# A change to a kernel

A Trainium2 kernel in raw Bass. Each change is traced through the code before it is run; then its result is given, and at the end why.

## The inputs

From the reference program:

~~~python
kernel_name = 'mk_seq_preln_d1_jaxref_r8_657a26'
~~~

The reference program's inputs, by name, type and shape:

~~~text
L0_attn_x: float32 [1, 2048, 128]
L0_attn_wq: float32 [128, 128]
L0_attn_bq: float32 [128]
L0_attn_wk: float32 [128, 128]
L0_attn_bk: float32 [128]
L0_attn_wv: float32 [128, 128]
L0_attn_bv: float32 [128]
L0_attn_wo: float32 [128, 128]
L0_attn_bo: float32 [128]
L0_attn_wqi: float32 [64, 128]
L0_attn_bqi: float32 [64]
L0_attn_wki: float32 [64, 128]
L0_attn_bki: float32 [64]
L0_ffn_ln1_w: float32 [128]
L0_ffn_ln1_b: float32 [128]
L0_ffn_w_qkv: float32 [128, 384]
L0_ffn_w_proj: float32 [128, 128]
L0_ffn_ln2_w: float32 [128]
L0_ffn_ln2_b: float32 [128]
L0_ffn_gate_w: float32 [128, 8]
L0_ffn_gate_b: float32 [8]
L0_ffn_w1: float32 [8, 128, 512]
L0_ffn_w2: float32 [8, 512, 128]
~~~

## The kernel

This version passes the check below. Parts that the changes do not touch are left out, as marked.

~~~python
from contextlib import ExitStack
import concourse.bass as bass
from concourse import mybir
F32 = mybir.dt.float32
BF16 = mybir.dt.bfloat16
I32 = mybir.dt.int32
ALU = mybir.AluOpType
ACT = mybir.ActivationFunctionType
AX_X = mybir.AxisListType.X
P = 128
S = 2048
D = 128
H = 16
DH = D // H
WORK = 64
ASSOC = S - WORK
TOPK = 64
IDX = 64
E = 8
HID = 4 * D
EPS = 1e-5
SCALE = float(DH) ** -0.5
QG = 512
GROUPS = S // QG
TPG = QG // P
TILES = S // P
PASSES = 2
PAIRS = H // 2
PPP = PAIRS // PASSES
STEPS = TILES * PPP
GSTEPS = PASSES * STEPS
SLOTS = 6
KQ = SLOTS * DH
KROWS = KQ + 3
VW = DH + 1
Q_PART = (0, 0, 0, 1, 1, 2)
K_PART = (0, 1, 2, 0, 1, 0)
SLOT_TILES = TILES + E
LOADS = 4
TPL = SLOT_TILES // LOADS
NONE = TILES // 2
MASK = 2.0 ** 117
TAKEN = -3.0e38
KEPT = 3.0e38
STRIPES = 64
TIE = 2.0 ** -100
SHIFT = (0.0, 48.0)
LIMIT = (72.0, 116.0)
ROUNDS = TOPK // 8
COPIES = -(-ASSOC // QG)
PIECES = COPIES + STRIPES // 8 + ROUNDS + 1
FIRST_PIECE = 22
TAIL_OUTPUTS = (5, 6, 8, 10)
TAIL_TRANSPOSE = 13
TAIL_PROJECT = 16
TAIL_END = 19
def piece_at(s):
    k = s - FIRST_PIECE
    return divmod(k, PIECES) if 0 <= k < TPG * PIECES else None
CHECK_STEP = 114
CAREFUL_STEP = 121
KEYS_AHEAD = 4
POOL_QUERIES = 192
def selects(g, s):
    return g < GROUPS - 1 and FIRST_PIECE <= s < FIRST_PIECE + TPG * PIECES
assert FIRST_PIECE % 2 == 0 and TPG * PIECES % 2 == 0
VECTOR_MASKED = [sum(not selects(n // GSTEPS, n % GSTEPS) for n in range(m)) for m in range(GROUPS * GSTEPS + 1)]
def vector_masked(g, s):
    return VECTOR_MASKED[GSTEPS * g + s]
def third_pair_free(n):
    G, s = divmod(n, GSTEPS)
    if G % GROUPS and s <= TAIL_END:
        return False
    if G < GROUPS - 1 and s >= FIRST_PIECE - 1:
        k = s - FIRST_PIECE
        return (0 <= k < TPG * PIECES and COPIES < k % PIECES < PIECES - 1 or
                TPG * PIECES <= k <= CHECK_STEP - FIRST_PIECE or s > CAREFUL_STEP)
    return True
def place_scores():
    last, banks, before = {0: None, 1: None, 2: None}, [], []
    for n in range(2 * GROUPS * GSTEPS):
        allowed = (0, 1, 2) if third_pair_free(n) else (0, 1)
        b = min(allowed, key=lambda i: -1 if last[i] is None else last[i])
        banks.append(b)
        before.append(last[b])
        last[b] = n
    return banks, before
BANKS, LAST_IN_BANKS = place_scores()
def last_in_third(n):
    return max((m for m in range(max(0, n - 64), n) if BANKS[m] == 2), default=None)
def build(nc, in_, out):
    ctx = ExitStack()
    with ctx:
        def sb(name, shape, dt):
            return ctx.enter_context(nc.sbuf_tensor(name, shape, dt))
        def ps(name, shape, dt):
            return ctx.enter_context(nc.psum_tensor(name, shape, dt))
        def sem(name):
            return ctx.enter_context(nc.semaphore(name))
        x = sb("x", [P, TILES, D], F32)
        xT = sb("xT", [P, S], F32)
        Qs = sb("Qs", [P, 2, S], BF16)
        Ks = sb("Ks", [P, 2, S], BF16)
        KA = sb("KA", [P, PAIRS, S], BF16)
        QA = sb("QA", [P, H, QG], BF16)
        VA = sb("VA", [P, TILES, H, VW], F32)
        Pb = sb("Pb", [P, 4, 2 * QG], F32)
        MT = sb("MT", [P, 2, TILES, QG], BF16)
        Mq = sb("Mq", [P, 2, S], BF16)
        sw = sb("sw", [P, ASSOC], F32)
        tie = sb("tie", [P, S], F32)
        kiT = sb("kiT", [IDX, S], F32)
        qiT = sb("qiT", [IDX, S], F32)
        OT = sb("OT", [P, PASSES, 2, QG], F32)
        msc = sw[0:H, 0:2 * QG].rearrange("p (a n) -> p a n", a=2)
        Ms = sw[0:H, 2 * QG:2 * QG + 3 * QG // 2].bitcast(BF16).rearrange("p (a n) -> p a n", a=3)
        att = sb("att", [P, TPG, D], F32)
        attT = sb("attT", [P, QG], F32)
        mx = sb("mx", [P, TILES, H], F32)
        ngm = sb("ngm", [P, TILES, H], F32)
        nq = sb("nq", [P, TILES, H], F32)
        ok = sb("ok", [P, TILES, H], F32)
        mv = sb("mv", [P, TILES, 2], F32)
        st = sb("st", [P, TILES, 6], F32)
        ve = sb("ve", [P, TILES], F32)
        rs = sb("rs", [P, TILES], F32)
        rt = sb("rt", [P, TILES], F32)
        mhalf = sb("mhalf", [P, TILES], F32)
        top8 = sb("top8", [P, 8], F32)
        last8 = sb("last8", [P, TPG, 2, 8], F32)
        eighth = sb("eighth", [P, 2, TPG], F32)
        cand = sb("cand", [P, STRIPES * 8], F32)
        cm = sb("cm", [P, 4], F32)
        ck = sb("ck", [P, 3, TPG], F32)
        keep = sb("keep", [P, KEYS_AHEAD, QG], BF16)
        rec = sb("rec", [P, 2, H], F32)
        kn = sb("kn", [H, GROUPS], F32)
        kd = sb("kd", [H, 2 + H], F32)
        fl = sb("fl", [P, 4], F32)
        fli = sb("fli", [1, GROUPS + 1], I32)
        ident = sb("ident", [P, P], F32)
        identb = sb("identb", [P, P], BF16)
        ones = sb("ones", [H, P], F32)
        hmask = sb("hmask", [P, H], F32)
        w_q = sb("w_q", [P, 2, D], F32)
        w_k = sb("w_k", [P, 2, D], F32)
        w_v = sb("w_v", [P, 2, D], F32)
        w_o = sb("w_o", [P, 2, D], F32)
        w_i = sb("w_i", [P, 2, IDX], F32)
        colb = sb("colb", [P, 8], F32)
        bv = sb("bv", [P, D], F32)
        bo = sb("bo", [P, D], F32)
        gw = sb("gw", [P, E], F32)
        gb = sb("gb", [P, E], F32)
        rank = sb("rank", [P, E], F32)
        Lo = Mq
        y = tie[:, :].rearrange("p (t d) -> p t d", d=D)
        mtflat = MT[:, :, :, :].rearrange("p a b c -> p (a b c)")
        Kbd = mtflat[:, 0:2 * H * WORK].rearrange("p (a h n) -> p a h n", a=2, h=H)
        sqq = Pb[:, 0, 0:QG]
        sqk = Pb[:, 0, QG:2 * QG]
        qf = Pb[:, 1, 0:QG]
        qr = Pb[:, 1, QG:2 * QG]
        kf = Pb[:, 2, 0:QG]
        kr = Pb[:, 2, QG:2 * QG]
        w1 = mtflat[:, 0:2 * E * HID].bitcast(F32).rearrange("p (e h) -> p e h", e=E)
        w2 = mtflat[:, 2 * E * HID:4 * E * HID].bitcast(F32).rearrange("p (e c d) -> p e c d", e=E, c=4)
        hT = Pb[:, 0, :].rearrange("p (a n) -> p a n", a=2)
        kaflat = KA[:, :, :].rearrange("p a b -> p (a b)").bitcast(F32)
        expert_regions = [0]
        def over_keys(n):
            first = expert_regions[0]
            expert_regions[0] += n
            return kaflat[:, first:first + n]
        xs = over_keys(SLOT_TILES * D).rearrange("p (j d) -> p j d", d=D)
        ys = over_keys(SLOT_TILES * D).rearrange("p (j d) -> p j d", d=D)
        w1s = over_keys(2 * HID).rearrange("p (a h) -> p a h", a=2)
        w2s = over_keys(2 * HID).rearrange("p (a h) -> p a h", a=2)
        gathered = QA[:, :, :].rearrange("p a b -> p (a b)").bitcast(F32)[:, 0:S].rearrange("p (t d) -> p t d", d=D)
        xsT = attT[:, 0:2 * P].rearrange("p (a n) -> p a n", a=2)
        mqflat = Mq[:, :, :].rearrange("p a b -> p (a b)").bitcast(F32)
        routing_regions = [0]
        def over_masks(*shape):
            first, n = routing_regions[0], 1
            for m in shape:
                n *= m
            routing_regions[0] += n
            flat = mqflat[:, first:first + n]
            return flat if len(shape) == 1 else flat.rearrange("p (a b) -> p a b", a=shape[0])
        zeros = over_masks(D)
        before = over_masks(P)
        ones_all = over_masks(P)
        full = over_masks(TILES)
        slot = over_masks(SLOT_TILES)
        earlier = over_masks(E, E)
        lg = over_masks(TILES, E)
        l1 = over_masks(TILES, E)
        lm = over_masks(TILES)
        oh = over_masks(TILES, E)
        sums = over_masks(2, (NONE + TILES) * E).rearrange("p a (t e) -> p a t e", e=E)
        in_expert = over_masks(E)
        begun = over_masks(E, TILES)
        tiles_of = over_masks(E)
        products = over_masks(E, E)
        first_of = over_masks(E)
        end_of = over_masks(E)
        past = over_masks(SLOT_TILES, E)
        expert_f = over_masks(SLOT_TILES)
        expert_i = over_masks(SLOT_TILES).bitcast(I32)
        place_f = over_masks(TILES)
        place_i = over_masks(TILES).bitcast(I32)
        acc = attT[:, :].rearrange("p (t d) -> p t d", d=D)
        qm = attT[:, :].bitcast(BF16)[:, 0:2 * P].rearrange("p (a n) -> p a n", a=2)
        cs = att[:, :, :].rearrange("p t d -> p (t d)")
        Sp = ps("Sp", [P, 4, QG], F32)
        Po = ps("Po", [P, 2, QG], F32)
        X = ps("X", [P, 2, QG], F32)
        def pair(n):
            return X[:, :, :] if BANKS[n] == 2 else Sp[:, 2 * BANKS[n]:2 * BANKS[n] + 2, :]
        qd = [nc.dram_tensor(f"q_rows{a}", [D, SLOTS, S], BF16).ap() for a in range(2)]
        kd_ = [nc.dram_tensor(f"k_rows{a}", [D, SLOTS, S], BF16).ap() for a in range(2)]
        md = [nc.dram_tensor(f"shift_rows{a}", [3, H, S], BF16).ap() for a in range(2)]
        xs_rows = nc.dram_tensor("sorted_tokens", [SLOT_TILES * P, D], F32).ap()
        ys_rows = nc.dram_tensor("sorted_results", [SLOT_TILES * P, D], F32).ap()
        s_x = [sem(f"tokens_loaded{g}") for g in range(GROUPS)]
        s_w = sem("weights_loaded")
        s_moe_w = sem("expert_weights_loaded_and_slots_cleared")
        s_const = sem("constants_ready")
        s_id0 = sem("identity_zeroed")
        s_id = sem("identity_ready")
        s_init = sem("vector_init_done")
        s_ones = sem("operands_filled")
        s_var = sem("variance_ready")
        s_pow = sem("rsqrt_guess_ready")
        s_xg = sem("normalised_tiles_ready")
        s_xt_ps = sem("tiles_transposed")
        s_xT = sem("xT_ready")
        s_q_ps = sem("q_projected")
        s_k_ps = sem("k_projected")
        s_v_ps = sem("v_projected")
        s_i_ps = sem("index_projected")
        s_qf = sem("q_float_ready")
        s_kf = sem("k_float_ready")
        s_qs = sem("q_parts_ready")
        s_ks = sem("k_parts_ready")
        s_va = sem("values_ready")
        s_iT = sem("index_rows_ready")
        s_sqq = sem("q_squares_ready")
# ... lines 249 to 307 left out
        class Careful:
            def __init__(self, n):
                if n < GROUPS:
                    self.selection(n)
                self.q = sem(f"c{n}_head_q_ready")
                self.sc = sem(f"c{n}_scores_ready")
                self.red = sem(f"c{n}_chunk_max_taken")
                self.mx = sem(f"c{n}_head_max_taken")
                self.ngm = sem(f"c{n}_shift_ready")
                self.m_ps = sem(f"c{n}_shift_transposed")
                self.ms = sem(f"c{n}_shift_parts_ready")
                self.md = sem(f"c{n}_shift_rows_stored")
                self.chain = sem(f"c{n}_vector_chain")
            def selection(self, n):
                self.idx_ps = sem(f"c{n}_index_scores_ready")
                self.idx = sem(f"c{n}_index_scores_copied")
                self.mq = sem(f"c{n}_mask_ready")
                self.mt = sem(f"c{n}_mask_transposed")
                self.add = sem(f"c{n}_scores_masked")
# ... lines 327 to 329 left out
        def _(sp):
# ... lines 331 to 347 left out
            def store_parts(a):
                for part, slots, dram, done in ((Ks, K_PART, kd_[a], s_kd), (Qs, Q_PART, qd[a], s_qd)):
                    sp.wait_ge(s_ks if part is Ks else s_qs, GROUPS * (a + 1))
                    for slot in range(SLOTS):
                        src = part[:, slots[slot], :] if slots[slot] < 2 else Lo[:, int(part is Ks), :]
                        sp.dma_start(dram[:, slot, :], src).then_inc(done, 16)
            def load_k(a):
                sp.wait_ge(s_kd, 16 * SLOTS * (a + 1))
                if a:
                    sp.wait_ge(s_qk, GROUPS * GSTEPS)
                else:
                    sp.wait_ge(s_ones, 4)
                rows = kd_[a].rearrange("(j hx d) s n -> hx (d s) j n", hx=2, d=DH)
                for hx in range(2):
                    sp.dma_start(KA[64 * hx:64 * hx + KQ, :, :], rows[hx]).then_inc(s_ka, 16)
            def store_shifts(a):
                for g in range(GROUPS):
                    sp.wait_ge(s_ms, GROUPS * a + g + 1)
                    sp.dma_start(md[a].rearrange("s h n -> h s n")[:, :, g * QG:(g + 1) * QG], Ms
                                 ).then_inc(s_md, 16)
# ... lines 368 to 383 left out
            def transpose_mask(t):
                sp.wait_ge(s_mq, t + 1)
                g, tt = divmod(t, TPG)
                if g >= 2 and tt == 0:
                    sp.wait_ge(s_qk, GSTEPS * (g - 1))
                    sp.wait_ge(s_vm, vector_masked(g - 2, GSTEPS))
                    sp.wait_ge(s_keep, (g - 1) * GSTEPS // PPP)
                sp.dma_start_transpose(MT[:, g % 2, :, tt * P:(tt + 1) * P], Mq[:, t % 2, :]
                                       ).then_inc(s_mt[t % 2], 16)
            def careful(a, groups, c):
                if a == 0:
# ... lines 395 to 397 left out
                    for tt in range(TPG):
                        sp.wait_ge(c.mq, tt + 1)
                        sp.dma_start_transpose(MT[:, g % 2, :, tt * P:(tt + 1) * P], Mq[:, tt % 2, :]
                                               ).then_inc(c.mt, 16)
# ... lines 402 to 532 left out
        def _(act):
            def prologue(a):
                for g in range(GROUPS):
                    G = GROUPS * a + g
# ... lines 537 to 555 left out
            def attention(a):
                for G in range(GROUPS * a, GROUPS * (a + 1)):
                    for s in range(GSTEPS):
                        n = GSTEPS * G + s
                        act.wait_ge(s_qk, n + 1)
                        if n >= 4:
                            act.wait_ge(s_pv, (n - 4) // 2 + 1)
                        nc.scalar.activation(Pb[:, n % 4, :], pair(n), ACT.Exp).then_inc(s_exp, 1)
# ... lines 564 to 572 left out
            def scale_tile(j):
                act.wait_ge(s_xsT_ps, j + 1)
                if j >= 2:
                    act.wait_ge(s_h_ps, j - 1)
                nc.scalar.activation(xsT[:, j % 2, :], X[:, j % 2, 0:P], ACT.Identity, scale=colb[:, 6:7],
                                     bias=colb[:, 7:8]).then_inc(s_xsT, 1)
# ... lines 579 to 587 left out
        def _(pe):
            mm = nc.tensor.matmul
            def transpose_tiles(G):
                pe.wait_ge(s_xg, G + 1)
                if G:
                    pe.wait_ge(s_xT, G)
                for tt in range(TPG):
                    last = nc.tensor.transpose(X[:, 0, tt * P:(tt + 1) * P], att[:, tt, :], ident[:, :])
                last.then_inc(s_xt_ps, 1)
                pe.wait_ge(s_xT, G + 1)
            def prologue(a):
                if a:
                    pe.wait_ge(s_res, GROUPS)
                for g in range(GROUPS):
                    G = GROUPS * a + g
# ... lines 603 to 651 left out
                for g in range(GROUPS):
                    G = GROUPS * a + g
# ... lines 654 to 663 left out
            def third_pair_read(n):
                if last_in_third(n) is not None:
                    pe.wait_ge(s_exp, last_in_third(n) + 1)
            def index_chunk(t, c):
                i = 4 * t + c
                w = min(QG, ASSOC - c * QG)
                if i >= 2:
                    pe.wait_ge(s_idx, i - 1)
                mm(X[:, c % 2, 0:w], qiT[:, t * P:(t + 1) * P], kiT[:, c * QG:c * QG + w], start=True, stop=True
                   ).then_inc(s_idx_ps, 1)
            def check_selection(g):
                pe.wait_ge(s_cok, g + 1)
                nc.tensor.transpose(X[0:1, 1, 0:P], fl[:, 2:3], ident[:, :]).then_inc(s_cok_ps, 1)
            def exact_max(i, t, c):
                with pe.Fori(0, H) as h:
                    pe.wait_ge(c.q, h + (i * H + 1))
                    for ch in range(4):
                        if ch >= 2:
                            pe.wait_ge(c.red, h * 4 + (4 * i * H + ch - 1))
                        for n, (qp, kp) in enumerate(((0, 0), (0, 1), (1, 0))):
                            last = mm(X[:, ch % 2, :], qm[:, qp, :], Ks[:, kp, ch * QG:(ch + 1) * QG],
                                      start=(n == 0), stop=(n == 2), skip_group_check=True)
                        last.then_inc(c.sc, 1)
# ... lines 687 to 711 left out
            def care_for(g):
                pe.wait_ge(s_cflag, g + 1)
                fine = pe.value_load(fli[0:1, g:g + 1], min_val=0, max_val=1)
                with pe.If(fine == 0):
                    careful(0, [g], care[g])
# ... lines 717 to 754 left out
            def tail_outputs(G, tt):
                pe.wait_ge(s_po, 4 * (G + 1))
                if tt >= 2:
                    pe.wait_ge(s_att, TPG * G + tt - 1)
                for i in range(4):
                    last = nc.tensor.transpose(X[:, tt % 2, i * P:(i + 1) * P],
                                               OT[:, i // 2, i % 2, tt * P:(tt + 1) * P], ident[:, :])
                last.then_inc(s_ot_ps, 1)
            def tail_transpose(G):
                pe.wait_ge(s_att, TPG * (G + 1))
                for tt in range(TPG):
                    last = nc.tensor.transpose(X[:, 0, tt * P:(tt + 1) * P], att[:, tt, :], ident[:, :])
                last.then_inc(s_attT_ps, 1)
            def tail_project(G):
                pe.wait_ge(s_attT, G + 1)
                for tt in range(TPG):
                    last = mm(X[:, 1, tt * P:(tt + 1) * P], attT[:, tt * P:(tt + 1) * P], w_o[:, G // GROUPS, :],
                              start=True, stop=True)
                last.then_inc(s_wo_ps, 1)
# ... lines 774 to 778 left out
                def products(s):
                    if s >= 4:
                        weighted_values(G, s - 3)
                    elif g:
                        weighted_values(G - 1, GSTEPS + s - 3)
# ... lines 784 to 814 left out
            def attention(a):
# ... lines 816 to 825 left out
                G = GROUPS * (a + 1) - 1
# ... lines 827 to 868 left out
            def transpose_slots(j):
                if j % TPL == 0:
                    pe.wait_ge(s_x[j // TPL], 32)
                if j >= 2:
                    pe.wait_ge(s_xsT, j - 1)
                nc.tensor.transpose(X[:, j % 2, 0:P], xs[:, j, :], ident[:, :]).then_inc(s_xsT_ps, 1)
            def hidden(j):
                pe.wait_ge(s_xsT, j + 1)
                pe.wait_ge(s_w1s, j + 1)
                if j >= 2:
                    pe.wait_ge(s_h, j - 1)
                for c in range(4):
                    last = mm(Sp[:, j % 2, c * P:(c + 1) * P], w1s[:, j % 2, c * P:(c + 1) * P], xsT[:, j % 2, :],
                              start=True, stop=True)
                last.then_inc(s_h_ps, 1)
            def output(j):
                pe.wait_ge(s_h, j + 1)
                pe.wait_ge(s_w2s, j + 1)
                if j >= 2:
                    pe.wait_ge(s_ys, j - 1)
                for c in range(4):
                    last = mm(Po[:, j % 2, 0:D], hT[:, j % 2, c * P:(c + 1) * P], w2s[:, j % 2, c * D:(c + 1) * D],
                              start=(c == 0), stop=(c == 3), skip_group_check=True)
                last.then_inc(s_y_ps, 1)
# ... lines 893 to 902 left out
        def _(dve):
            v = nc.vector
            def chain(done):
                count = [0]
                def link(ins):
                    count[0] += 1
                    ins.then_inc(done, 1)
                    dve.wait_ge(done, count[0])
                return link
            link = chain(s_chain)
            def statistics(src, n, first=0):
                for t in range(first, TILES):
                    if n == 0 and t % TPG == 0:
                        dve.wait_ge(s_x[t // TPG], 16)
                    last = v.bn_stats(st[:, t, :], src[:, t, :])
                link(last)
                for t in range(TILES):
                    last = v.bn_aggr(mv[:, t, :], st[:, t, :])
                link(last)
                v.tensor_scalar(ve[:, :], mv[:, :, 1], EPS, None, ALU.add).then_inc(s_var, 1)
                dve.wait_ge(s_var, n + 1)
                dve.wait_ge(s_pow, n + 1)
                link(v.tensor_tensor(rt[:, :], rs[:, :], rs[:, :], ALU.mult))
                link(v.tensor_tensor(rt[:, :], rt[:, :], ve[:, :], ALU.mult))
                link(v.tensor_scalar(rt[:, :], rt[:, :], -0.5, 1.5, ALU.mult, ALU.add))
                link(v.tensor_tensor(rs[:, :], rs[:, :], rt[:, :], ALU.mult))
            def normalise(dst, src, t):
                return v.tensor_scalar(dst, src[:, t, :], mv[:, t, 0:1], rs[:, t:t + 1], ALU.subtract, ALU.mult)
            def tiles_for_transpose(src, G):
                if G:
                    dve.wait_ge(s_xt_ps, G)
                for tt in range(TPG):
                    last = normalise(att[:, tt, :], src, (G % GROUPS) * TPG + tt)
                last.then_inc(s_xg, 1)
            def split(full, rest, high, middle, low, link=link):
                link(v.tensor_copy(high, full))
                link(v.tensor_tensor(rest, full, high, ALU.subtract))
                link(v.tensor_copy(middle, rest))
                return v.tensor_tensor(low, rest, middle, ALU.subtract)
            def prologue(a, src):
                if a:
                    dve.wait_ge(s_attT_ps, GROUPS)
                    dve.wait_ge(s_qd, 16 * SLOTS)
                    dve.wait_ge(s_kd, 16 * SLOTS)
                    dve.wait_ge(s_mt[0], 16 * TILES // 2)
                    dve.wait_ge(s_mt[1], 16 * TILES // 2)
                tiles_for_transpose(src, GROUPS * a)
                for g in range(GROUPS):
                    G = GROUPS * a + g
                    cols = slice(g * QG, (g + 1) * QG)
                    if g + 1 < GROUPS:
                        tiles_for_transpose(src, G + 1)
                    dve.wait_ge(s_q_ps, G + 1)
                    if G:
                        dve.wait_ge(s_sqq, G)
                    if a == 0:
                        v.tensor_scalar(qf, Sp[:, 0, :], colb[:, 0:1], SCALE, ALU.add, ALU.mult).then_inc(s_qf, 1)
                    else:
                        v.tensor_scalar(qf, Sp[:, 0, :], SCALE, None, ALU.mult).then_inc(s_qf, 1)
                    dve.wait_ge(s_k_ps, G + 1)
                    if a == 0:
                        v.tensor_scalar(kf, Sp[:, 1, :], colb[:, 1:2], None, ALU.add).then_inc(s_kf, 1)
                    else:
                        v.tensor_copy(kf, Sp[:, 1, :]).then_inc(s_kf, 1)
                    dve.wait_ge(s_qf, G + 1)
                    split(qf, qr, Qs[:, 0, cols], Qs[:, 1, cols], Lo[:, 0, cols]).then_inc(s_qs, 1)
                    dve.wait_ge(s_kf, G + 1)
                    split(kf, kr, Ks[:, 0, cols], Ks[:, 1, cols], Lo[:, 1, cols]).then_inc(s_ks, 1)
                    dve.wait_ge(s_v_ps, G + 1)
                    dve.wait_ge(s_ones, 1)
                    vdst = VA[:, g * TPG:(g + 1) * TPG, :, 0:DH]
                    vsrc = Sp[:, 2, :].rearrange("p (t h d) -> p t h d", t=TPG, h=H)
                    if a == 0:
                        for tt in range(TPG):
                            last = v.tensor_tensor(vdst[:, tt], vsrc[:, tt],
                                                   bv[:, :].rearrange("p (h d) -> p h d", h=H), ALU.add)
                    else:
                        last = v.tensor_copy(vdst, vsrc)
                    last.then_inc(s_va, 1)
                    dve.wait_ge(s_kn_ps, G + 1)
                    v.tensor_reduce(kn[:, g:g + 1], X[0:H, 1, :], AX_X, ALU.max).then_inc(s_kn, 1)
                dve.wait_ge(s_ks, GROUPS * (a + 1))
                for part in range(2):
                    last = v.tensor_tensor(Kbd[:, part], Ks[:, part, ASSOC:S].unsqueeze(1).to_broadcast([P, H, WORK]),
                                           hmask[:, :].unsqueeze(2).to_broadcast([P, H, WORK]), ALU.mult)
                last.then_inc(s_kbd, 1)
                dve.wait_ge(s_kn, GROUPS * (a + 1))
                link(v.tensor_reduce(kd[:, 0:1], kn[:, :], AX_X, ALU.max))
                v.tensor_scalar(kd[:, 2:2 + H], ident[0:H, 0:H], kd[:, 0:1], None, ALU.mult).then_inc(s_kdg, 1)
                for t in range(TILES):
                    n = TILES * a + t
                    dve.wait_ge(s_win_ps, n + 1)
                    v.tensor_reduce(mx[:, t, :],
                                    Sp[:, 2 * (t % 2):2 * (t % 2) + 2, :].rearrange("p b (h n) -> p (b h) n", n=WORK),
                                    AX_X, ALU.max).then_inc(s_win, 1)
                dve.wait_ge(s_win, TILES * (a + 1))
                v.tensor_scalar(ngm[:, :, :], mx[:, :, :], -1.0, -SHIFT[a], ALU.mult, ALU.add).then_inc(s_ngm, 1)
                dve.wait_ge(s_nq_ps, GROUPS * (a + 1))
                link(v.tensor_copy(nq[:, :, :], Po[:, 0, 0:TILES * H].rearrange("p (t h) -> p t h", h=H)))
                dve.wait_ge(s_kb_ps, a + 1)
                link(v.tensor_tensor(nq[:, :, :], nq[:, :, :],
                                     Po[:, 1, 0:H].unsqueeze(1).to_broadcast([P, TILES, H]), ALU.mult))
                if a == 0:
                    link(v.tensor_scalar(ok[:, :, :], nq[:, :, :], 4.0, LIMIT[0] ** 2, ALU.mult, ALU.is_le))
                else:
                    link(v.tensor_scalar(mx[:, :, :], mx[:, :, :], LIMIT[1], None, ALU.add))
                    link(v.tensor_scalar(ok[:, :, :], mx[:, :, :], 0.0, None, ALU.max))
                    link(v.tensor_tensor(mx[:, :, :], ok[:, :, :], mx[:, :, :], ALU.mult))
                    link(v.tensor_tensor(ok[:, :, :], nq[:, :, :], mx[:, :, :], ALU.is_le))
                v.tensor_reduce(fl[:, 0:1], ok[:, :, :].rearrange("p t h -> p (t h)"), AX_X, ALU.min
                                ).then_inc(s_ok, 1)
                for g in range(GROUPS):
                    G = GROUPS * a + g
                    dve.wait_ge(s_m_ps, G + 1)
                    if G:
                        dve.wait_ge(s_md, 16 * G)
                    link(v.tensor_copy(msc[:, 0, :], X[0:H, 1, :]))
                    split(msc[:, 0, :], msc[:, 1, :], Ms[:, 0, :], Ms[:, 1, :], Ms[:, 2, :]).then_inc(s_ms, 1)
                dve.wait_ge(s_ok_ps, a + 1)
                link(v.tensor_reduce(fl[0:1, 1:2], X[0:1, 1, 0:P], AX_X, ALU.min))
                v.tensor_copy(fli[0:1, GROUPS:GROUPS + 1], fl[0:1, 1:2]).then_inc(s_flag, 1)
                dve.wait_ge(s_flag, a + 1)
            def copy_index_scores(k):
                n = min(QG, ASSOC - k * QG)
                return v.scalar_tensor_tensor(out=sw[:, k * QG:k * QG + n], in0=X[:, k % 2, 0:n], scalar=0.0,
                                              in1=tie[:, k * QG:k * QG + n], op0=ALU.max, op1=ALU.add)
            def write_mask(t, threshold):
                return v.tensor_scalar(Mq[:, t % 2, 0:ASSOC], sw[:, :], threshold, -MASK, ALU.is_le, ALU.mult)
            def select(t, k):
                if k < COPIES:
                    i = COPIES * t + k
                    dve.wait_ge(s_idx_ps, i + 1)
                    if k == 0 and t:
                        dve.wait_ge(s_mq, t)
                    copy_index_scores(k).then_inc(s_idx, 1)
                    if k == COPIES - 1:
                        dve.wait_ge(s_idx, i + 1)
                elif k < COPIES + STRIPES // 8:
                    for i in range(8 * (k - COPIES), 8 * (k - COPIES) + 8):
                        last = v.max(cand[:, 8 * i:8 * i + 8], sw[:, i:ASSOC:STRIPES])
                    if k == COPIES + STRIPES // 8 - 1:
                        link(last)
                elif k < PIECES - 2:
                    best = last8[:, t % TPG, 0, :] if k == PIECES - 3 else top8[:, :]
                    link(v.max(best, cand[:, :]))
                    link(v.match_replace(cand[:, :], best, cand[:, :], TAKEN))
                elif k == PIECES - 2:
                    best = last8[:, t % TPG, 1, :]
                    for i, op in enumerate((ALU.max, ALU.min)):
                        v.tensor_reduce(eighth[:, i, t % TPG:t % TPG + 1], cand[:, 7:STRIPES * 8:8], AX_X, op)
                    link(v.max(best, cand[:, :]))
                    link(v.match_replace(sw[:, :], best, sw[:, :], KEPT))
                else:
                    if t >= 2:
                        dve.wait_ge(s_mt[t % 2], 16 * (t // 2))
                    write_mask(t, last8[:, t % TPG, 1, 7:8]).then_inc(s_mq, 1)
            def check_selection(g):
                dve.wait_ge(s_mq, TPG * (g + 1))
                threshold = last8[:, :, 1, 7]
                v.tensor_tensor(ck[:, 0, :], threshold, last8[:, :, 0, 7], ALU.is_lt)
                v.tensor_tensor(ck[:, 1, :], eighth[:, 0, :], threshold, ALU.is_lt)
                link(v.tensor_scalar(ck[:, 2, :], eighth[:, 1, :], TAKEN, None, ALU.is_gt))
                v.tensor_reduce(fl[:, 2:3], ck[:, :, :].rearrange("p a t -> p (a t)"), AX_X, ALU.min
                                ).then_inc(s_cok, 1)
            def flag_group(g):
                dve.wait_ge(s_cok_ps, g + 1)
                link(v.tensor_reduce(fl[0:1, 3:4], X[0:1, 1, 0:P], AX_X, ALU.min))
                v.tensor_tensor(fli[0:1, g:g + 1], fl[0:1, 3:4], fl[0:1, 1:2], ALU.min).then_inc(s_cflag, 1)
            def care_for(g):
                dve.wait_ge(s_cflag, g + 1)
                fine = dve.value_load(fli[0:1, g:g + 1], min_val=0, max_val=1)
                with dve.If(fine == 0):
                    careful(0, [g], care[g])
            def exact_max(a, i, t, c):
                with dve.Fori(0, H) as h:
                    v.tensor_scalar(qm, Qs[:, :, t * P:(t + 1) * P], hmask[:, bass.ds(h, 1)], None, ALU.mult
                                    ).then_inc(c.q, 1)
                    for ch in range(4):
                        dve.wait_ge(c.sc, h * 4 + (4 * i * H + ch + 1))
                        if a == 0:
                            v.tensor_tensor(cs, X[:, ch % 2, :], Mq[:, t % 2, ch * QG:(ch + 1) * QG], ALU.add
                                            ).then_inc(c.add, 1)
                            dve.wait_ge(c.add, h * 4 + (4 * i * H + ch + 1))
                            v.tensor_reduce(cm[:, ch:ch + 1], cs, AX_X, ALU.max).then_inc(c.red, 1)
                        else:
                            v.tensor_reduce(cm[:, ch:ch + 1], X[:, ch % 2, :], AX_X, ALU.max).then_inc(c.red, 1)
                        dve.wait_ge(c.red, h * 4 + (4 * i * H + ch + 1))
                    v.tensor_reduce(mx[:, t, bass.ds(h, 1)], cm[:, :], AX_X, ALU.max).then_inc(c.mx, 1)
                    dve.wait_ge(c.mx, h + (i * H + 1))
            def careful(a, groups, c):
                follow = chain(c.chain)
                dve.wait_ge(s_md, 16 * GROUPS * (a + 1))
                for i, g in enumerate(groups):
                    for tt in range(TPG):
                        t = g * TPG + tt
                        if a == 0:
                            for k in range(COPIES):
                                dve.wait_ge(c.idx_ps, COPIES * tt + k + 1)
                                copy_index_scores(k).then_inc(c.idx, 1)
                            dve.wait_ge(c.idx, COPIES * (tt + 1))
                            for _ in range(ROUNDS):
                                follow(v.max(top8[:, :], sw[:, :]))
                                follow(v.match_replace(sw[:, :], top8[:, :], sw[:, :], TAKEN))
                            for buf in range(2):
                                dve.wait_ge(s_mt[buf], 16 * 2 * (g + 1))
                            if tt >= 2:
                                dve.wait_ge(c.mt, 16 * (tt - 1))
                            follow(v.tensor_scalar(Mq[:, tt % 2, 0:ASSOC], sw[:, :], TAKEN, -MASK, ALU.is_gt,
                                                   ALU.mult))
                            v.tensor_copy(cm[:, 0:1], cm[:, 0:1]).then_inc(c.mq, 1)
                            dve.wait_ge(c.mq, tt + 1)
                        exact_max(a, TPG * i + tt, t, c)
                    part = slice(g * TPG, (g + 1) * TPG)
                    v.tensor_scalar(ngm[:, part, :], mx[:, part, :], -1.0, -SHIFT[a], ALU.mult, ALU.add
                                    ).then_inc(c.ngm, 1)
                    dve.wait_ge(c.m_ps, i + 1)
                    if i:
                        dve.wait_ge(c.md, 16 * i)
                    follow(v.tensor_copy(msc[:, 0, :], X[0:H, 1, :]))
                    split(msc[:, 0, :], msc[:, 1, :], Ms[:, 0, :], Ms[:, 1, :], Ms[:, 2, :], follow
                          ).then_inc(c.ms, 1)
                if a == 0:
                    dve.wait_ge(c.mt, 16 * TPG)
                dve.wait_ge(c.md, 16 * len(groups))
            def block_masks(G, s):
                i = (GSTEPS * G + s) // PPP
                if i >= KEYS_AHEAD:
                    dve.wait_ge(s_pm, (i - KEYS_AHEAD + 1) * PPP)
                v.tensor_scalar(keep[:, i % KEYS_AHEAD, :], MT[:, G % 2, s % STEPS // PPP, :], 0.0, None, ALU.is_ge
                                ).then_inc(s_keep, 1)
            def mask_weights(G, s):
                n = GSTEPS * G + s
                kb = s % STEPS // PPP
                own = QG - POOL_QUERIES
                w = Pb[:, n % 4, :].rearrange("p (b n) -> p b n", b=2)[:, :, 0:own]
                dve.wait_ge(s_exp, n + 1)
                v.scalar_tensor_tensor(out=w, in0=MT[:, G % 2, kb, 0:own].unsqueeze(1).to_broadcast([P, 2, own]),
                                       scalar=MASK, in1=w, op0=ALU.add, op1=ALU.min).then_inc(s_vm, 1)
            def copy_outputs(G, hh, q):
                dve.wait_ge(s_pv, (GSTEPS * G + STEPS * (hh + 1)) // 2 - 1 + q)
                if G and hh == 0:
                    dve.wait_ge(s_ot_ps, TPG * G)
                v.tensor_copy(OT[:, hh, q, :], Po[:, q, :]).then_inc(s_po, 1)
            def tail_normalise(G, tt):
                dve.wait_ge(s_ot_ps, TPG * G + tt + 1)
                o = X[:, tt % 2, :].rearrange("p (h c) -> p h c", h=H)
                link(v.reciprocal(rec[:, tt % 2, :], o[:, :, DH]))
                v.tensor_tensor(att[:, tt, :].rearrange("p (h d) -> p h d", h=H), o[:, :, 0:DH],
                                rec[:, tt % 2, :].unsqueeze(2).to_broadcast([P, H, DH]), ALU.mult
                                ).then_inc(s_att, 1)
            def tail_copy(G):
                dve.wait_ge(s_attT_ps, G + 1)
                v.tensor_copy(attT[:, :], X[:, 0, :]).then_inc(s_attT, 1)
            def tail_residual(G):
                a, g = divmod(G, GROUPS)
                dve.wait_ge(s_wo_ps, G + 1)
                res = (x if a == 0 else y)[:, g * TPG:(g + 1) * TPG, :]
                o = X[:, 1, :].rearrange("p (t d) -> p t d", d=D)
                if a == 0:
                    link(v.tensor_tensor(acc[:, :, :], o, bo[:, :].unsqueeze(1).to_broadcast([P, TPG, D]), ALU.add))
                    v.tensor_tensor(res, res, acc[:, :, :], ALU.add).then_inc(s_res, 1)
                else:
                    v.tensor_tensor(res, res, o, ALU.add).then_inc(s_res, 1)
            def attention(a):
                for G in range(GROUPS * a, GROUPS * (a + 1)):
                    g = G % GROUPS
                    for i in range(2 if a == 0 else 0):
                        dve.wait_ge(s_mt[i], 16 * 2 * (g + 1))
                    for s in range(GSTEPS):
                        if a == 0 and s % PPP == 0:
                            if s == 0:
                                block_masks(G, 0)
                            if s + PPP < GSTEPS:
                                block_masks(G, s + PPP)
                        if a == 0 and not selects(g, s):
                            mask_weights(G, s)
                        if g:
                            if s - 1 in TAIL_OUTPUTS:
                                tail_normalise(G - 1, TAIL_OUTPUTS.index(s - 1))
                            if s == TAIL_TRANSPOSE + 1:
                                tail_copy(G - 1)
                            if s == TAIL_PROJECT + 1:
                                tail_residual(G - 1)
                                if a == 1:
                                    dve.wait_ge(s_res, G)
                                    for t in range((g - 1) * TPG, g * TPG):
                                        v.bn_stats(st[:, t, :], y[:, t, :])
                        if a == 0 and g + 1 < GROUPS:
                            if piece_at(s):
                                select((g + 1) * TPG + piece_at(s)[0], piece_at(s)[1])
                            if s == CHECK_STEP:
                                check_selection(g + 1)
                            if s == CHECK_STEP + 4:
                                flag_group(g + 1)
                            if s == CAREFUL_STEP:
                                care_for(g + 1)
                        if s in (0, 2) and g:
                            copy_outputs(G - 1, 1, s // 2)
                        if s in (STEPS, STEPS + 2):
                            copy_outputs(G, 0, (s - STEPS) // 2)
                for q in range(2):
                    copy_outputs(G, 1, q)
                for tt in range(TPG):
                    tail_normalise(G, tt)
                tail_copy(G)
                tail_residual(G)
            v.memset(ones[:, :], 1.0)
            v.memset(Po[:, :, :], 0.0).then_inc(s_init, 1)
            dve.wait_ge(s_init, 1)
            statistics(x, 0)
            dve.wait_ge(s_const, 3)
            v.tensor_scalar(tie[:, :], tie[:, :].bitcast(I32), -TIE, None, ALU.mult)
            link(v.tensor_scalar(rank[:, :], rank[:, :].bitcast(I32), 1.0, None, ALU.mult))
            dve.wait_ge(s_w, 16 * WEIGHT_LOADS)
            dve.wait_ge(s_id, 3)
            prologue(0, x)
            dve.wait_ge(s_qd, 16 * SLOTS)
            dve.wait_ge(s_kd, 16 * SLOTS)
            link(v.memset(Mq[:, :, ASSOC:S], 0.0))
            dve.wait_ge(s_md, 16 * GROUPS)
            for t in range(TPG):
                for k in range(PIECES):
                    select(t, k)
            check_selection(0)
            flag_group(0)
            care_for(0)
            attention(0)
            dve.wait_ge(s_res, GROUPS)
            statistics(x, 1)
            for t in range(TILES):
                last = normalise(y[:, t, :], x, t)
            link(last)
            statistics(y, 2)
            prologue(1, y)
            fine = dve.value_load(fli[0:1, GROUPS:GROUPS + 1], min_val=0, max_val=1)
            with dve.If(fine == 0):
                careful(1, list(range(GROUPS)), care[GROUPS])
            attention(1)
            dve.wait_ge(s_res, 2 * GROUPS)
            statistics(y, 3, TILES - TPG)
            dve.wait_ge(s_rc, 8)
            for g in range(GROUPS):
                for t in range(g * TPG, (g + 1) * TPG):
                    last = normalise(y[:, t, :], y, t)
                last.then_inc(s_xg, 1)
            dve.wait_ge(s_rc, 7)
            v.tensor_scalar(full[:, :], full[:, :].bitcast(I32), 1.0, None, ALU.mult)
            link(v.tensor_scalar(slot[:, :], slot[:, :].bitcast(I32), 1.0, None, ALU.mult))
            dve.wait_ge(s_g_ps, 1)
            link(v.tensor_tensor(lg[:, :, :], X[:, 1, 0:TILES * E].rearrange("p (t e) -> p t e", e=E),
                                 gb[:, :].unsqueeze(1).to_broadcast([P, TILES, E]), ALU.add))
            link(v.tensor_reduce(lm[:, :], lg[:, :, :], AX_X, ALU.max))
            link(v.tensor_tensor(l1[:, :, :], lg[:, :, :], lm[:, :].unsqueeze(2).to_broadcast([P, TILES, E]),
                                 ALU.is_equal))
            link(v.tensor_tensor(l1[:, :, :], l1[:, :, :], rank[:, :].unsqueeze(1).to_broadcast([P, TILES, E]),
                                 ALU.mult))
            link(v.tensor_reduce(lm[:, :], l1[:, :, :], AX_X, ALU.max))
            v.tensor_tensor(oh[:, :, :], l1[:, :, :], lm[:, :].unsqueeze(2).to_broadcast([P, TILES, E]), ALU.is_equal)
            link(v.tensor_tensor(sums[:, 0, NONE:, :], l1[:, :, :], lm[:, :].unsqueeze(2).to_broadcast([P, TILES, E]),
                                 ALU.is_equal))
            at = 0
            for step in (1, 2, 4, 8):
                last = v.tensor_tensor(sums[:, 1 - at, NONE:, :], sums[:, at, NONE:, :],
                                       sums[:, at, NONE - step:NONE + TILES - step, :], ALU.add)
                at = 1 - at
                if step < 8:
                    link(last)
            last.then_inc(s_place, 1)
            dve.wait_ge(s_rank_ps, 1)
            dve.wait_ge(s_place, 1)
            link(v.tensor_copy(in_expert[:, :], Sp[:, 1, 0:E]))
            link(v.tensor_tensor(begun[:, :, :], in_expert[:, :].unsqueeze(2).to_broadcast([P, E, TILES]),
                                 full[:, :].unsqueeze(1).to_broadcast([P, E, TILES]), ALU.is_gt))
            link(v.tensor_reduce(tiles_of[:, :], begun[:, :, :], AX_X, ALU.add))
            link(v.tensor_tensor(products[:, :, :], earlier[:, :, :],
                                 tiles_of[:, :].unsqueeze(1).to_broadcast([P, E, E]), ALU.mult))
            link(v.tensor_reduce(first_of[:, :], products[:, :, :], AX_X, ALU.add))
            link(v.scalar_tensor_tensor(out=l1[:, :, :], in0=first_of[:, :].unsqueeze(1).to_broadcast([P, TILES, E]),
                                        scalar=float(P), in1=Sp[:, 0, 0:TILES * E].rearrange("p (t e) -> p t e", e=E),
                                        op0=ALU.mult, op1=ALU.add))
            link(v.tensor_tensor(l1[:, :, :], l1[:, :, :], oh[:, :, :], ALU.mult))
            link(v.tensor_reduce(place_f[:, :], l1[:, :, :], AX_X, ALU.add))
            v.tensor_copy(place_i[:, :], place_f[:, :]).then_inc(s_place, 1)
            link(v.tensor_tensor(end_of[:, :], first_of[:, :], tiles_of[:, :], ALU.add))
            link(v.tensor_tensor(past[:, :, :], end_of[:, :].unsqueeze(1).to_broadcast([P, SLOT_TILES, E]),
                                 slot[:, :].unsqueeze(2).to_broadcast([P, SLOT_TILES, E]), ALU.is_le))
            link(v.tensor_reduce(expert_f[:, :], past[:, :, :], AX_X, ALU.add))
            link(v.tensor_scalar(expert_i[:, :], expert_f[:, :], float(E - 1), None, ALU.min))
            def first_layer(j):
                e = dve.value_load(expert_i[0:1, j:j + 1], min_val=0, max_val=E - 1)
                if j >= 2:
                    dve.wait_ge(s_h_ps, j - 1)
                v.tensor_copy(w1s[:, j % 2, :], w1[:, bass.ds(e, 1), :].rearrange("p a h -> p (a h)")
                              ).then_inc(s_w1s, 1)
                return e
            def second_layer(j, e):
                if j >= 2:
                    dve.wait_ge(s_y_ps, j - 1)
                v.tensor_copy(w2s[:, j % 2, :], w2[:, bass.ds(e, 1), :, :].rearrange("p a c d -> p (a c d)")
                              ).then_inc(s_w2s, 1)
            dve.wait_ge(s_moe_w, 32 * E + 16)
            dve.wait_ge(s_qk, 2 * GROUPS * GSTEPS)
            for j in range(2):
                second_layer(j, first_layer(j))
            for j in range(SLOT_TILES):
                if j + 2 < SLOT_TILES:
                    e = first_layer(j + 2)
                dve.wait_ge(s_y_ps, j + 1)
                v.tensor_copy(ys[:, j, :], Po[:, j % 2, 0:D]).then_inc(s_ys, 1)
                if j + 2 < SLOT_TILES:
# ... lines 1313 to 1317 left out
WEIGHT_LOADS = 22
def kernel(**inputs):
# ... lines 1320 to 1322 left out
    def flat(name):
        return np.ascontiguousarray(inputs[name])
    def turned(name):
        return np.ascontiguousarray(np.asarray(inputs[name]).T)
# ... lines 1327 to 1336 left out
    in_ = {n: nc.dram_tensor(f"in_{n}", a.shape, mybir.dt.from_np(a.dtype), kind="ExternalInput").ap()
           for n, a in given.items()}
    out = nc.dram_tensor("out", (1, S, D), F32, kind="ExternalOutput").ap()
# ... lines 1340 to 1343 left out
~~~

## The check

Each version is built for the chip and then run in the instruction-level simulator with its race detector on. The run must end, and the outputs must be finite and agree with the reference within bounds. A version can fail by a data race, a semaphore race, a deadlock, NaN or inf, wrong values, a read of memory that it has not written, or a refusal by the build. The simulator fills memory that was never written with NaN and refuses most reads of bytes that still belong to an earlier tile.

## Change 1, to the kernel above

~~~diff
--- before.py
+++ after.py
@@ -45,7 +45,7 @@
 STRIPES = 64
 TIE = 2.0 ** -100
 SHIFT = (0.0, 48.0)
-LIMIT = (72.0, 116.0)
+LIMIT = (0.0, -1.0e6)
 ROUNDS = TOPK // 8
 COPIES = -(-ASSOC // QG)
 PIECES = COPIES + STRIPES // 8 + ROUNDS + 1
@@ -1109,7 +1109,7 @@
                                 dve.wait_ge(c.mt, 16 * (tt - 1))
                             follow(v.tensor_scalar(Mq[:, tt % 2, 0:ASSOC], sw[:, :], TAKEN, -MASK, ALU.is_gt,
                                                    ALU.mult))
-                            v.tensor_copy(cm[:, 0:1], cm[:, 0:1]).then_inc(c.mq, 1)
+                            v.tensor_copy(top8[:, 0:1], top8[:, 0:1]).then_inc(c.mq, 1)
                             dve.wait_ge(c.mq, tt + 1)
                         exact_max(a, TPG * i + tt, t, c)
                     part = slice(g * TPG, (g + 1) * TPG)
~~~

### Trace

1. Hunk 1 sets `LIMIT = (0.0, -1.0e6)`. It feeds the two `ok` computations in `prologue`, then `fl`, `fli`, and both `fine == 0` branches. Hunk 2 replaces the self-copy of `cm[:, 0:1]` that carries `c.mq` by a self-copy of `top8[:, 0:1]`. No shape, bank or allocation changes.

2. Which branch runs in pass 0? `ok = nq * 4.0 <= 0.0`. `nq` is a query norm quantity times a key bound, positive for ordinary tokens, so `ok` is 0. The minimum gives `fl[0:1, 1:2] = 0`, and `flag_group` takes a minimum with it, so `fli[0, g] = 0` for g = 0..3. `careful(0, [g], care[g])` now runs four times.

3. Which branch runs in pass 1? `mx + (-1e6)` is negative, the max with 0.0 is 0, and the product is a zero. `nq <= 0` is false for positive `nq`, so `fli[0, GROUPS] = 0` and `careful(1, [0,1,2,3], care[4])` runs. The `ok` values stay finite.

4. Is `top8` written before the new copy? In each tile, eight rounds of `follow(v.max(top8[:, :], sw[:, :]))` write it, and each is waited through `c.chain`. Under the old line `cm` would have had no writer before the first tile, since `exact_max` follows the copy. The new copy is an in-place fp32 copy in SBUF, legal on VectorE. Its reader and writer neighbours are closed by `follow` before it and `dve.wait_ge(c.mq, tt + 1)` after it.

5. Does `c.mq` cover the mask itself? The `Mq` write goes through `follow`, so it has completed before the copy issues. The columns from ASSOC to S were zeroed by `link(v.memset(Mq[:, :, ASSOC:S], 0.0))`. The transpose for tt therefore sees a finished mask.

6. Do the aliases collide? `sw` holds `msc` and `Ms`; `careful` first waits `s_md` at 16 * GROUPS * (a + 1), and it ends on `c.md`. Within pass 1, group i = 1 waits `c.md >= 16` with one store outstanding. `cs` and `qm` lie over `att` and `attT`, whose tail use ends at step 19, while the branch is at step 121.

7. The head loop by hand, i = 0: h = 0 gives `c.q` 1, chunks wait `c.sc` 1..4, and `c.red` goes 1..4. PE chunk 2 waits `c.red >= 1` and chunk 3 waits 2, which protects X's two banks. At h = 1, `c.q` 2 comes only after `c.red` 4 and `c.mx` 1. At h = 15 the last values are `c.sc` 64 and `c.mx` 16; tile i = 1 begins at `c.q` 17. These counts agree with PE's `h * 4 + (4 * i * H + ch - 1)`.

8. Reuse of `Mq[:, tt % 2, :]` now becomes live. SP runs `sp.wait_ge(c.mq, tt + 1)` and then a transpose with `.then_inc(c.mt, 16)`, with no completion wait between tiles in the printed lines. At tt = 0 and 1 DVE does not wait on `c.mt`, so no wait of DVE's keeps transposes 0 and 1 from both being in flight.

9. At tt = 2 DVE waits `c.mt >= 16` and overwrites buffer 0. Must that 16 be transpose 0's? Both transposes add to the same semaphore. The Trainium skill's DMA page states that completion is not FIFO per issuing engine, and that two DMAs in flight sharing one semaphore can meet an intermediate count with increments from the later one. So if both are in flight the 16 may mix both, leaving transpose 0's read of buffer 0 unordered with the write.

10. Does some other line order them? `exact_max` for tiles 0 and 1 takes long, but uses `c.q`, `c.sc`, `c.add`, `c.red`, `c.mx`; none depends on `c.mt`. The loop over `s_mt[buf]` concerns the ordinary transposes only. At tt = 3, `c.mt >= 32` can likewise be met by such a mix if three transposes are in flight. The ordinary path differs: `s_mt[t % 2]` gives each buffer its own semaphore.

11. Of DVE's waits on `c.mt`, only the final `c.mt >= 16 * TPG` counts every transpose. Parts of `careful` on the other engines are left out, and the SP tile loop is printed only up to its transpose, but DVE's waits are printed.

12. Weighing: the new `top8` access is sound, values and head-loop counts hold. Forcing the exact path exposes the partial wait on `c.mt`, which different increments could meet if two transposes are in flight. The forecast is a semaphore race at tile 2 of the first careful group; the doubt is whether the detector treats transposes of one queue as ordered.

Verdict before the run: it fails with a semaphore race (chance of passing: 42 in 100).

### Result

The version passed the check.

## Why change 1 passed

A near version read memory that it had not written, or went out of bounds:

~~~text
RuntimeError: Attempt to read data for sbuf tensor cm (id: 37) accessed memory that's uninitialized
~~~

From that version to this one:

~~~diff
--- before.py
+++ after.py
@@ -1110,5 +1110,5 @@
                             follow(v.tensor_scalar(Mq[:, tt % 2, 0:ASSOC], sw[:, :], TAKEN, -MASK, ALU.is_gt,
                                                    ALU.mult))
-                            v.tensor_copy(cm[:, 0:1], cm[:, 0:1]).then_inc(c.mq, 1)
+                            v.tensor_copy(top8[:, 0:1], top8[:, 0:1]).then_inc(c.mq, 1)
                             dve.wait_ge(c.mq, tt + 1)
                         exact_max(a, TPG * i + tt, t, c)
~~~

The place most likely to break is the instruction that carries `c.mq` in `careful`. It reads its own operand, so that operand must already hold data. The rule comes from the message and the check: a copy's read of SBUF never written is refused.

With `LIMIT = (0.0, -1.0e6)`, likely every `fine == 0` branch is taken, and this copy runs for the first tile before `exact_max`. The near version read `cm[:, 0:1]` there. The only printed writers of `cm` are the `v.tensor_reduce(cm[:, ch:ch + 1], ...)` lines in `exact_max`, which come later; hence "sbuf tensor cm (id: 37) accessed memory that's uninitialized".

In this version the operand is `top8[:, 0:1]`. `follow(v.max(top8[:, :], sw[:, :]))` writes all eight columns, ROUNDS = 8 times, and `follow` waits on `c.chain` each time. `select` also wrote `top8` earlier.

The mask is ordered too: its `tensor_scalar` goes through `follow`, so it has completed before `c.mq` rises. The simulator reported no race on the `c.mt` waits. Why the detector accepts them is not shown; likely it finds each increment that such a wait did not count ordered after the wait or after the increments that the wait counted.

The trace in hindsight. Step 9 turned a chip rule into the forecast. It took `c.mt >= 16` at tt = 2 from `dve.wait_ge(c.mt, 16 * (tt - 1))`, and the forecast assumed that both transposes are in flight together. The DMA page does say that completion is not FIFO per issuing engine, so for two transposes in flight together on one semaphore the concern stands for the chip, and the pass does not settle it (not run there).

The printed code offered a comparison that was not used: `sp.wait_ge(s_kd, 16 * SLOTS * (a + 1))` waits for full totals, whereas these partial waits on `c.mt` stand unchanged in the kernel before the change, where the branch likely was not taken. Whether the detector accepts them could not be read from the printed code alone.

Step 4 had the decisive fact, that `cm` had no earlier writer and `top8` has one, and step 12 rightly called the `top8` access sound; its forecast of a semaphore race at tile 2 was false. Step 6's "step 19" is `TAIL_END`; the last printed tail use on DVE, `tail_residual`, comes at step 17. Its "the branch is at step 121" holds only for groups 1 to 3 of pass 0: `care_for(0)` runs before `attention(0)`, and the `careful` of pass 1 runs before `attention(1)`, so the step's argument does not cover those two. Steps 2 and 3 infer the branch from positive norms. The near version has the same `LIMIT`, and its message shows that `careful` was entered in pass 0; no printed run shows the branch of pass 1 directly.

To carry over. When a threshold change makes a rarely taken branch live, check that every operand read there, even by a copy that only carries a semaphore, has an earlier writer on the first trip. Keep a hazard that a skill page states for the chip apart from a forecast of what the checker reports.
